# A change to a kernel

A Trainium2 kernel in Tile. Each change is traced through the code before it is run; then its result is given, and at the end why.

## The kernel

This version passes the check below.

~~~python
from collections import defaultdict
from contextlib import ExitStack
import concourse.bass as bass
import concourse.tile as tile
from concourse import mybir
from concourse.bass import ts
from concourse.masks import make_identity
from concourse._compat import with_exitstack
FP = mybir.dt.float32
FR = mybir.dt.float32r
AF = mybir.ActivationFunctionType
ALU = mybir.AluOpType
AX = mybir.AxisListType
EPS = 1e-5
BIG = 1e30
P = 128
T = 512
C = 512
DH = 16
H = C // DH
W = DH + 1
NB = T // P
NC = C // P
NG = H // 4
WIDTH = H * W + 32 - W + 1
STEPS = 6
MM = 1.0
TR = 0.15
M1 = 0.27
S_SETS = [[(3, 0, 512)], [(0, 384, 128), (2, 0, 384)], [(1, 0, 256)]]
S_DIAG = [(384, 512), (256, 512), (128, 256)]
ST_SETS = [[(0, 0, 512)], [(3, 0, 128), (1, 128, 384)], [(2, 0, 256)]]
class InOrder:
    def __init__(self, tc, engine):
        self.tc, self.engine = tc, engine
    def __getattr__(self, name):
        f = getattr(self.engine, name)
        def call(*args, **kwargs):
            return self.tc.keep_in_program_order(f(*args, **kwargs))
        return call
class Block:
    def __init__(self, tc, ctx, a):
        self.tc, self.a = tc, a
        nc = self.nc = tc.nc
        self.pe = InOrder(tc, nc.tensor)
        self.dve = InOrder(tc, nc.vector)
        self.act = InOrder(tc, nc.scalar)
        self.pool = InOrder(tc, nc.gpsimd)
        self.sp = InOrder(tc, nc.sync)
        self.B = a["x"].shape[0]
        self.F = a["wd"].shape[0]
        self.NF = self.F // P
        pool = lambda name, **k: ctx.enter_context(tc.tile_pool(name=name, **k))
        self.const = pool("const", bufs=1)
        self.work = pool("work", bufs=2)
        self.small = pool("small", bufs=5)
        self.dram = pool("dram", bufs=1, space=bass.MemoryType.DRAM)
        self.ps_s = pool("ps_s", bufs=1, space=bass.MemoryType.PSUM)
        self.ps_t = pool("ps_t", bufs=1, space=bass.MemoryType.PSUM)
        self.ps_av = pool("ps_av", bufs=1, space=bass.MemoryType.PSUM)
        self.ps_d = pool("ps_d", bufs=3, space=bass.MemoryType.PSUM)
        self.todo = defaultdict(list)
        self.step = 0
        self.exact = False
        for name in "xts xns xnts x1s x2ts ks qs mxs nms pts avs ots ocs rcs wts hts wfs yas xrs pieces".split():
            setattr(self, name, {})
        self.constants()
    def tile(self, shape, tag, bufs=None, pool=None, dtype=FP):
        kw = {} if bufs is None else {"bufs": bufs}
        return (pool or self.work).tile(shape, dtype, tag=tag, name=tag, **kw)
    def psum(self, name):
        return self.ps_d.tile([P, 512], FP, tag="d", name=name)
    def later(self, steps, f, *args):
        self.todo[self.step + steps].append((f, args))
    def constants(self):
        nc, a, con = self.nc, self.a, self.const
        for tb in range(NB):
            self.load_x(0, tb, ("x", "xr")[tb // 2], 2)
        ncol = sum(n for _, n in a["cols"][1])
        cols = con.tile([P, ncol], FP, tag="cols", name="cols")
        self.sp.dma_start(out=cols, in_=a["cols"][0])
        self.col, at = {}, 0
        for name, n in a["cols"][1]:
            self.col[name] = cols[:, at : at + n]
            at += n
        turn = con.tile([P, 2, T], FP, tag="turn", name="turn")
        self.cos, self.sin = turn[:, 0, :], turn[:, 1, :]
        nc.scalar.dma_start(out=turn, in_=a["turn"])
        for half in range(2):
            self.load_w(0, "q", half)
        for tb in range(NB):
            self.load_x(1, tb, "x1", 4)
        for half in range(2):
            self.load_w(0, "k", half)
        self.ident = con.tile([P, P], FP, tag="ident", name="ident")
        make_identity(nc, self.ident)
        self.neghalf = con.tile([P, 1], FP, tag="neghalf", name="neghalf")
        nc.gpsimd.memset(self.neghalf, -0.5)
        self.row = {}
        for name in ("bo", "dscale"):
            self.row[name] = con.tile([P, C], FP, tag=name, name=name)
            nc.scalar.dma_start(out=self.row[name], in_=a[name].partition_broadcast(P))
        self.gh = con.tile([P, self.NF], FP, tag="gh", name="gh")
        self.gu = con.tile([P, self.NF], FP, tag="gu", name="gu")
        self.mask = con.tile([P, 2 * P], FP, tag="mask", name="mask")
        nc.gpsimd.memset(self.mask, 0.0)
        for i in range(2):
            m = self.mask[:, ts(i, P)]
            nc.gpsimd.affine_select(
                out=m, in_=m, compare_op=ALU.is_ge, fill=-BIG, base=0, pattern=[[-1, P]], channel_multiplier=1
            )
        self.v17 = []
        for i in range(2):
            t = con.tile([P, NB, WIDTH], FP, tag=f"v17_{i}", name=f"v17_{i}")
            nc.gpsimd.memset(t, 0.0)
            nc.gpsimd.memset(t[:, :, DH : H * W : W], 1.0)
            self.v17.append(t)
        self.one = con.tile([P, P], FR, tag="one", name="one")
        nc.vector.memset(self.one.bitcast(FP), 1.0)
        self.qd, self.kd, self.od, self.rd = [], [], [], []
        for par in range(2):
            for c in range(NC):
                self.qd.append(self.dram.tile([P, 2, T], FP, tag=f"qd{par}{c}", name="qd"))
                self.kd.append(self.dram.tile([2, P, T], FP, tag=f"kd{par}{c}", name="kd"))
                self.od.append(self.dram.tile([8 * 32, T], FP, tag=f"od{par}{c}", name="od"))
                self.rd.append(self.dram.tile([8, T], FP, tag=f"rd{par}{c}", name="rd"))
        self.wgs = self.dram.tile([self.NF, P, 2, NC, P], FP, tag="wgs", name="wgs")
        self.wds = self.dram.tile([self.F, C], FP, tag="wds", name="wds")
        self.wd = con.tile([P, self.NF, C], FR, tag="wd", name="wd")
        self.xn1 = self.dram.tile([P, NC, T], FP, tag="xn1", name="xn1")
        self.odd = con.tile([P, 2 * self.NF], FP, tag="odd", name="odd")
        self.flag = con.tile([1, 1], mybir.dt.int32, tag="flag", name="flag")
        self.ones = con.tile([P, 1], FP, tag="ones", name="ones")
        nc.vector.memset(self.ones, 1.0)
    def load_checks(self):
        a, n = self.a, 2 * NC * P
        ht = self.tile([P, self.NF, T], "ht", bufs=1).rearrange("p f t -> p (f t)")
        xl = self.tile([P, NC, T], "xntfl", bufs=1).rearrange("p c t -> p (c t)")
        places = [ht[:, ts(i, n)] for i in range(self.NF * T // n)] + [xl[:, ts(i, n)] for i in range(NC * T // n)]
        small = [tag for tag, k in (("oc", 4), ("q2", 3), ("kh", 3), ("kl", 3)) for _ in range(k)]
        self.wgu0, self.wd0 = [], []
        def load(f):
            w = places.pop() if 3 <= f < self.NF - 1 else self.tile([P, n], "wf", bufs=3)
            self.sp.dma_start(out=w, in_=a["wgu"][f].rearrange("p w c j -> p (w c j)"))
            self.wgu0.append(w)
        for f in range(self.NF - 1):
            load(f)
        for f in range(self.NF):
            tag = small.pop()
            w = self.tile([P, C], tag, bufs=4 if tag == "oc" else 3)
            self.sp.dma_start(out=w, in_=a["wd"][ts(f, P), :])
            self.wd0.append(w)
        self.load_last = lambda: load(self.NF - 1)
    def check_weights(self):
        def check(i, w, r):
            self.act.copy(r, w)
            self.dve.scalar_tensor_tensor(w, w, 1.0, r, ALU.mult, ALU.not_equal, accum_out=self.odd[:, i : i + 1])
        def gate_up(f):
            if f == 1:
                self.load_last()
            w = self.wgu0[f]
            check(f, w, self.tile(list(w.shape), "pt", bufs=4, dtype=FR))
        def down(f):
            check(self.NF + f, self.wd0[f], self.wd[:, f, :])
        def total():
            n = self.small.tile([P, 1], FP, tag="ln_ve", name="odd_sum")
            self.dve.reduce_sum(out=n, in_=self.odd, axis=AX.X)
            p = self.psum("pm")
            self.pe.matmul(p[0:1, 0:1], n, self.ones, start=True, stop=True)
            self.dve.tensor_copy(self.flag, p[0:1, 0:1])
        return [lambda f=f, g=g: g(f) for g in (gate_up, down) for f in range(self.NF)] + [total]
    def load_x(self, b, tb, tag="x", bufs=2):
        t = self.tile([P, C], tag, bufs=bufs)
        self.sp.dma_start(out=t, in_=self.a["x"][b, ts(tb, P), :])
        self.xts[b, tb] = t
    def load_w(self, b, name, half):
        t = self.tile([P, NC, C // 2] if name in "qk" else [P, NC // 2, C], "w", bufs=4)
        self.sp.dma_start(out=t, in_=self.a["w" + name][half])
        self.wts[b, name, half] = t
    def load_xn1(self):
        t = self.xnts["a", 1] = self.tile([P, NC, T], "xnta", bufs=1)
        self.sp.dma_start(out=t, in_=self.xn1)
    def stats(self, src):
        st = self.small.tile([P, 6], FP, tag="ln_st", name="ln_st")
        mv = self.small.tile([P, 2], FP, tag="ln_mv", name="ln_mv")
        ve = self.small.tile([P, 1], FP, tag="ln_ve", name="ln_ve")
        rstd = self.small.tile([P, 1], FP, tag="ln_rstd", name="ln_rstd")
        shift = self.small.tile([P, 1], FP, tag="ln_sh", name="ln_sh")
        self.dve.bn_stats(out=st, in_=src)
        self.dve.bn_aggr(out=mv, in_=st)
        self.dve.tensor_scalar_add(ve, mv[:, 1:2], EPS)
        self.pool.tensor_tensor(rstd, ve, self.neghalf, ALU.pow)
        self.pool.tensor_scalar(shift, mv[:, 0:1], rstd, -1.0, ALU.mult, ALU.mult)
        return rstd, shift
    def scaled(self, out, src, mr):
        self.act.activation(out, src, AF.Identity, bias=mr[1], scale=mr[0])
    def turn(self, tiles, key, tb, to, big):
        st = {}
        def go(c):
            if c == 0:
                st["p"] = self.psum("px")
            self.pe.transpose(st["p"][:, ts(c, P)], tiles[key, tb][:, ts(c, P)], self.ident)
            if c == NC - 1:
                del tiles[key, tb]
                p = st["p"].rearrange("p (c t) -> p c t", c=NC)
                if big == "xntf" and self.exact:
                    if tb == 0:
                        to[key] = [self.tile([P, NC, T], big + i, bufs=1, dtype=FR) for i in ("", "l")]
                    hi, lo = (t[:, :, ts(tb, P)] for t in to[key])
                    self.act.copy(hi, p)
                    self.dve.tensor_tensor(lo, p, hi, ALU.subtract)
                    return
                if tb == 0:
                    to[key] = self.tile([P, self.NF if big == "ht" else NC, T], big, bufs=1)[:, 0:NC, :]
                self.act.copy(to[key][:, :, ts(tb, P)], p)
        return [(TR, lambda c=c: go(c)) for c in range(NC)]
    def product(self, name, n, lhs, rhs, tail, cost=MM):
        st = {}
        def go(i):
            if i == 0:
                st["p"] = self.psum(name)
            self.pe.matmul(st["p"], lhs(i), rhs(i), start=(i == 0), stop=(i == n - 1))
            if i == n - 1:
                tail(st["p"])
        return [(cost, lambda i=i: go(i)) for i in range(n)]
    def norm_1(self, b, tb):
        xt = self.xts.pop((b, tb))
        mr = self.stats(xt)
        def rest():
            xn = self.tile([P, C], "xn", bufs=2)
            self.scaled(xn, xt, mr)
            self.xns[("a", b), tb] = xn
            if tb + 2 < NB:
                self.load_x(b, tb + 2)
        return rest
    def v_block(self, b, tb):
        def tail(p):
            self.act.copy(
                self.v17[b % 2][:, tb, 0 : H * W].rearrange("p (h w) -> p h w", w=W)[:, :, 0:DH],
                p.rearrange("p (h d) -> p h d", d=DH),
            )
        return self.product("pv", NC, lambda c: self.xnts["a", b][:, c, ts(tb, P)], lambda c: self.wts[b, "v", c // 2][:, c % 2, :], tail)
    def fold_bias(self):
        bo = self.row["bo"]
        def tail(p):
            self.dve.tensor_tensor(bo, p, bo, ALU.add)
        return self.product(
            "po",
            NC,
            lambda c: self.col["bv"][:, c : c + 1].to_broadcast([P, P]),
            lambda c: self.wts[-1, "o", c // 2][:, c % 2, :],
            tail,
        )
    def qk_block(self, b, name, c):
        bias = self.col["b" + name]
        st = {}
        def tail(p):
            ya = st["a"] = self.tile([P, T], "ya", bufs=1)
            ys = st["s"] = self.tile([P, T], "ys", bufs=1)
            for h in range(2):
                i, o = slice(64 * h, 64 * h + 64), slice(64 - 64 * h, 128 - 64 * h)
                self.act.activation(ys[o, :], p[i, :], AF.Identity, bias=bias[i, c : c + 1])
            self.dve.scalar_tensor_tensor(ya, p, bias[:, c : c + 1], self.cos, ALU.add, ALU.mult)
            self.pool.tensor_tensor(ys, ys, self.sin, ALU.mult)
        def rest():
            ya, ys = st["a"], st["s"]
            self.dve.tensor_tensor(ya, ya, ys, ALU.add)
            hi, lo = st["y"] = [self.tile([P, T], n, bufs=2, dtype=FR) for n in ("yh", "yl")]
            self.act.copy(hi, ya)
            self.pool.tensor_tensor(lo, ya, hi, ALU.subtract)
        def store():
            i = (b % 2) * NC + c
            for part, y in enumerate(st["y"]):
                if name == "q":
                    d = self.qd[i][:, part, :].rearrange("(h r) t -> h r t", r=DH)
                else:
                    d = self.kd[i][part].rearrange("(h r) t -> h r t", r=DH)
                for h in range(2):
                    self.sp.dma_start(out=d[:, 8 * h : 8 * h + 8, :], in_=y[64 * h : 64 * h + 64, :].bitcast(FP))
        return self.product(
            "p" + name, NC, lambda i: self.wts[b, name, c // 2][:, i, ts(c % 2, P)], lambda i: self.xnts["a", b][:, i, :], tail
        ), rest, store
    def o_block(self, b, tb):
        st = {}
        def tail(p):
            x1 = st["x1"] = self.tile([P, C], "x1", bufs=4)
            self.dve.tensor_tensor(x1, p, self.row["bo"], ALU.add)
            st["mr"] = self.stats(x1)
        def rest_1():
            x1 = self.x1s[b, tb] = st["x1"]
            self.scaled(x1, x1, st["mr"])
            self.pool.tensor_tensor(x1, x1, self.xrs.pop((b, tb)), ALU.add)
            if tb + 2 < NB:
                self.load_xr(b, tb + 2)
        def rest_2():
            st["mr"] = self.stats(st["x1"])
        def rest_3():
            xn = self.tile([P, C], "xn", bufs=2)
            self.scaled(xn, st["x1"], st["mr"])
            self.xns[("f", b), tb] = xn
        return self.product(
            "po", NC, lambda c: self.ocs[b, c][:, ts(tb, P)], lambda c: self.wts[b, "o", c // 2][:, c % 2, :], tail
        ), rest_1, rest_2, rest_3
    def load_xr(self, b, tb):
        t = self.tile([P, C], "xr", bufs=2)
        self.sp.dma_start(out=t, in_=self.a["x"][b, ts(tb, P), :])
        self.xrs[b, tb] = t
    def load_wf(self, b, f):
        if self.exact:
            t = self.tile([P, 2, NC, P], "wf", bufs=3, dtype=FR)
            self.sp.dma_start(out=t.bitcast(FP), in_=self.wgs[f])
        else:
            t = self.tile([P, 2, NC, P], "wf", bufs=3)
            self.sp.dma_start(out=t, in_=self.a["wgu"][f])
        self.wfs[b, f] = t
    def gate_up(self, b, f):
        st = {}
        def tail_g(p):
            st["g"] = p
            sg = st["sg"] = self.tile([P, T], "sg", bufs=2)
            self.act.activation(sg, p, AF.Tanh, scale=self.gh[:, f : f + 1])
            self.dve.scalar_tensor_tensor(sg, sg, 1.0, p, ALU.add, ALU.mult)
        def tail_u(p):
            if f == 0:
                self.hts[b] = self.tile([P, self.NF, T], "ht", bufs=1)
            self.dve.scalar_tensor_tensor(self.hts[b][:, f, :], p, self.gu[:, f : f + 1], st["sg"], ALU.mult, ALU.mult)
        if self.exact:
            x = lambda i: self.xnts["f", b][i % 2][:, i // 2, :]
            w = lambda k: (lambda i: self.wfs[b, f][:, k, i // 2, :])
            g = self.product("pg", 2 * NC, w(0), x, tail_g, M1)
            return g + self.product("pu", 2 * NC, w(1), x, tail_u, M1)
        x = lambda c: self.xnts["f", b][:, c, :]
        g = self.product("pg", NC, lambda c: self.wfs[b, f][:, 0, c, :], x, tail_g)
        u = self.product("pu", NC, lambda c: self.wfs[b, f][:, 1, c, :], x, tail_u)
        return g + u
    def down(self, b, tb):
        st = {}
        def tail(p):
            y = st["y"] = self.tile([P, C], "y", bufs=2)
            self.dve.tensor_tensor(y, p, self.row["dscale"], ALU.mult)
            st["mr"] = self.stats(y)
        def rest():
            y = st["y"]
            self.scaled(y, y, st["mr"])
            self.pool.tensor_tensor(y, y, self.x1s.pop((b, tb)), ALU.add)
        def store():
            self.sp.dma_start(out=self.a["out"][b, ts(tb, P), :], in_=st["y"])
        if self.exact:
            return self.product(
                "pd",
                2 * self.NF,
                lambda i: self.pieces[b, tb, i // 8][i % 2][:, i // 2 % 4, :],
                lambda i: self.wd[:, i // 2, :],
                tail,
                M1,
            ), rest, store
        return self.product(
            "pd", self.NF, lambda f: self.hts[b][:, f, ts(tb, P)], lambda f: self.wd[:, f, :], tail
        ), rest, store
    def split(self, b, tb, k):
        n = min(4, self.NF - 4 * k)
        h = self.hts[b][:, 4 * k : 4 * k + n, ts(tb, P)]
        hi, lo = (self.tile([P, 4, P], i, bufs=2, dtype=FR) for i in ("hh", "hl"))
        self.act.copy(hi[:, 0:n, :], h)
        self.pool.tensor_tensor(lo[:, 0:n, :], h, hi[:, 0:n, :], ALU.subtract)
        self.pieces[b, tb, k] = hi, lo
    @staticmethod
    def merge(items, f, after, key=None):
        items.append(("after", after, f, key))
    @staticmethod
    def laid(items):
        out, waiting = [], []
        for item in items:
            if item[0] == "after":
                waiting.append([*item[1:]])
                continue
            if item[0] == "need":
                for w in [w for w in waiting if w[2] == item[1]]:
                    out.append((0, w[1]))
                    waiting.remove(w)
                continue
            out.append(item)
            for w in waiting:
                w[0] -= item[0]
            for w in [w for w in waiting if w[0] <= 0]:
                out.append((0, w[1]))
                waiting.remove(w)
        return out + [(0, w[1]) for w in waiting]
    def dense(self, b):
        L = []
        nxt, old = b + 1 < self.B, b >= 1
        o, bn = b - 1, b + 1
        do = lambda f, *args: L.append((0, lambda: f(*args)))
        def qk(name, c):
            items, rest, store = self.qk_block(bn, name, c)
            L.extend(items)
            self.merge(L, rest, 3)
            self.merge(L, store, 5.5)
        if nxt:
            for tb in range(NB):
                L += self.v_block(bn, tb)
            for c in range(NC):
                if c < 2:
                    do(self.load_w, o, "o", c)
                qk("q", c)
                if c % 2:
                    do(self.load_w, bn, "k", c // 2)
        elif b < self.B:
            L.append((28 * MM, lambda: None))
        if not nxt:
            for half in range(2):
                do(self.load_w, o, "o", half)
        later = []
        if old:
            do(self.load_xr, o, 0)
            do(self.load_xr, o, 1)
            for tb in range(NB):
                items, *rests = self.o_block(o, tb)
                L += items
                for r, k in zip(rests, (3.5, 6.5, 9.5)):
                    if r is rests[2] and tb >= 2:
                        later.append(r)
                    else:
                        self.merge(L, r, k, ("f", tb))
        for c in range(NC):
            if old:
                if c < 2:
                    do(self.load_wf, o, c)
                L.append(("need", ("f", c)))
                L += self.turn(self.xns, ("f", o), c, self.xnts, "xntf")
                if c < 2:
                    self.merge(L, later[c], 5, ("f", c + 2))
            if nxt:
                qk("k", c)
        return L
    def load_group(self, n):
        b, g = divmod(n, NG)
        i, rows = (b % 2) * NC + g // 2, slice(64 * (g % 2), 64 * (g % 2) + 64)
        q = self.tile([P, T], "q2", bufs=3, dtype=FR)
        self.sp.dma_start(out=q.bitcast(FP), in_=self.qd[i][rows, :, :].rearrange("r i t -> (r i) t"))
        ks = []
        for part, tag in enumerate(("kh", "kl")):
            t = self.tile([P, T], tag, bufs=3, dtype=FR)
            k = self.kd[i][part, rows, :].unsqueeze(1).to_broadcast([64, 2, T])
            self.sp.dma_start(out=t.bitcast(FP), in_=k)
            ks.append(t)
        self.qs[n], self.ks[n] = q, ks
    def scores(self, n, m, i):
        third, pair = divmod(i, 2)
        ps = pm = None
        todo = []
        if 0 <= n < self.B * NG:
            ps = self.ps_t.tile([P, 2, T], FP, tag="st", name="st")
            q, ks, mx = self.qs[n], self.ks[n], self.mxs[n]
            for jj in range(2):
                j = 32 * (2 * pair + jj)
                r, r2 = slice(j, j + 32), slice(j, j + 2)
                todo.append([])
                for kb, at, w in ST_SETS[third]:
                    out, x = ps[:, jj, at : at + w], q[r, T - w : T]
                    todo[-1] += [
                        (out, ks[0][r, ts(kb, P)], x, True, False),
                        (out, ks[1][r, ts(kb, P)], x, False, False),
                        (out, self.one[r2, :], mx[r2, T - w : T], False, True),
                    ]
        if 0 <= m < self.B * NG:
            if n < 0 and i % 2:
                pm = self.ps_t.tile([P, 2, T], FP, tag="st", name="st")
            else:
                pm = self.ps_s.tile([P, 2, T], FP, tag="s", name="s")
            q, ks = self.qs[m], self.ks[m]
            for jj in range(2):
                j = 32 * (2 * (1 - pair) + jj)
                r = slice(j, j + 32)
                todo.append([])
                for qb, at, w in S_SETS[third]:
                    out, x = pm[:, jj, at : at + w], q[r, ts(qb, P)]
                    todo[-1] += [(out, x, ks[0][r, 0:w], True, False), (out, x, ks[1][r, 0:w], False, True)]
        for i in range(max((len(t) for t in todo), default=0)):
            for t in todo:
                if i < len(t):
                    out, l, r, first, last = t[i]
                    self.pe.matmul(out, l, r, start=first, stop=last)
        if ps is not None:
            self.weights(n, third, pair, ps)
        if pm is not None:
            self.maxima(m, third, 1 - pair, pm)
    def maxima(self, m, third, pair, s):
        if m not in self.nms:
            self.nms[m] = self.tile([P, 4, NB], "nm", bufs=2)
        nm = self.nms[m]
        blocks = S_SETS[third]
        first, last = S_DIAG[third]
        diag = s[:, :, first:last]
        mask = self.mask[:, 0 : last - first].unsqueeze(1).to_broadcast([P, 2, last - first])
        self.dve.tensor_tensor(diag, diag, mask, ALU.add)
        for qb, at, w in blocks:
            self.dve.tensor_reduce(
                out=nm[:, 2 * pair : 2 * pair + 2, qb], in_=s[:, :, at : at + w], axis=AX.X, op=ALU.max, negate=True
            )
    def turn_maxima(self, m):
        p = self.psum("pm")
        self.pe.transpose(p[0:16, 0:P], self.nms.pop(m).rearrange("p j b -> p (j b)"), self.ident)
        hi, lo = [self.tile([16, P], i, bufs=1, dtype=FR) for i in ("nmh", "nml")]
        self.act.copy(hi, p[0:16, 0:P])
        self.dve.tensor_tensor(lo, p[0:16, 0:P], hi, ALU.subtract)
        mx = self.mxs[m] = self.tile([P, T], "mx", bufs=2, dtype=FR)
        def put():
            for i, t in enumerate((hi, lo)):
                self.sp.dma_start(out=mx[i:P:32, :].bitcast(FP), in_=t.bitcast(FP))
        self.later(1, put)
    def weights(self, n, third, pair, ps):
        pt = self.tile([P, 2, T], "pt", bufs=4)
        w = sum(w for _, _, w in ST_SETS[third])
        self.act.activation(pt[:, :, :w], ps[:, :, :w], AF.Exp, scale=0.25)
        if len(ST_SETS[third]) == 2:
            d = pt[:, :, 0 : 2 * P]
            pat = [[0, 2], [0, 2], [1, P]]
        else:
            d = pt[:, :, 0:P]
            pat = [[0, 2], [1, P]]
        self.pool.affine_select(out=d, in_=d, compare_op=ALU.is_ge, fill=0.0, base=0, pattern=pat, channel_multiplier=-1)
        self.pts[n, third, pair] = pt
    def values(self, n, third):
        b, g = divmod(n, NG)
        if third == 0:
            self.avs[n] = self.ps_av.tile([P, T], FP, tag="av", name="av")
        av = self.avs[n]
        for kb, at, w in ST_SETS[third]:
            for j in range(4):
                h = 4 * g + j
                self.pe.matmul(
                    av[32 * j : 32 * j + 32, T - w : T],
                    self.v17[b % 2][:, kb, h * W : h * W + 32],
                    self.pts[n, third, j // 2][:, j % 2, at : at + w],
                    start=(kb == 0),
                    stop=(third == 2),
                )
        for pair in range(2):
            del self.pts[n, third, pair]
        if third == 2:
            del self.ks[n], self.qs[n], self.mxs[n]
            ot = self.tile([P, T], "ot", bufs=1)
            self.act.copy(ot, self.avs.pop(n))
            i = (b % 2) * NC + g // 2
            self.later(1, lambda: self.sp.dma_start(out=self.od[i][P * (g % 2) : P * (g % 2) + P, :], in_=ot))
            if g % 2:
                self.later(2, self.sums, b, g // 2)
    def sums(self, b, c):
        i = (b % 2) * NC + c
        od = self.od[i].rearrange("(h w) t -> h w t", w=32)
        s = self.tile([P, 32], "sum", bufs=2)
        self.sp.dma_start(out=s, in_=od[:, DH, :].rearrange("h (u t) -> h u t", t=32))
        oc = self.ocs[b, c] = self.tile([P, T], "oc", bufs=4)
        self.sp.dma_start(out=oc, in_=od[:, 0:DH, :])
        self.later(1, self.sums_2, b, c, s)
    def sums_2(self, b, c, s):
        i = (b % 2) * NC + c
        self.dve.reciprocal(s, s)
        self.sp.dma_start(out=self.rd[i].rearrange("h (u t) -> h u t", t=32), in_=s)
        rc = self.tile([P, T], "xr", bufs=2)
        self.sp.dma_start(out=rc, in_=self.rd[i].unsqueeze(1).to_broadcast([8, DH, T]))
        self.later(2, lambda: self.pool.tensor_tensor(self.ocs[b, c], self.ocs[b, c], rc, ALU.mult))
    def run_list(self, L, steps):
        L = self.laid(L)
        total = sum(c for c, _ in L)
        done, i = 0.0, 0
        for s in range(steps):
            goal = total * (s + 1) / steps
            while i < len(L) and (done + L[i][0] / 2 < goal or s == steps - 1):
                L[i][1]()
                done += L[i][0]
                i += 1
            yield
    def ffn_list(self, o, nxt2):
        L = []
        do = lambda f, *args: L.append((0, lambda: f(*args)))
        NK = (self.NF + 3) // 4
        for f in range(self.NF if o is not None else 0):
            if f + 2 < self.NF:
                do(self.load_wf, o, f + 2)
            L += self.gate_up(o, f)
            if self.exact and (f % 4 == 3 or f == self.NF - 1):
                do(self.split, o, 0, f // 4)
            if nxt2 is not None:
                if 3 <= f < 7:
                    do(self.load_w, nxt2, "vq"[(f - 3) // 2], (f - 3) % 2)
                elif 7 <= f < 9:
                    do(self.load_x, nxt2, f - 7)
        if o is None:
            for tb in range(2):
                do(self.load_x, nxt2, tb)
            for k in range(4):
                do(self.load_w, nxt2, "vq"[k // 2], k % 2)
        for tb in range(NB):
            if nxt2 is not None:
                st = {}
                def first(tb=tb, st=st):
                    st["rest"] = self.norm_1(nxt2, tb)
                do(first)
                self.merge(L, lambda st=st: st["rest"](), 4, ("a", tb))
            if o is not None:
                items, rest, store = self.down(o, tb)
                if self.exact and tb + 1 < NB:
                    for k in range(NK):
                        L += items[8 * k : 8 * k + 8]
                        do(self.split, o, tb + 1, k)
                else:
                    L += items
                self.merge(L, rest, 4)
                self.merge(L, store, 8)
            if nxt2 is not None:
                L.append(("need", ("a", tb)))
                L += self.turn(self.xns, ("a", nxt2), tb, self.xnts, "xnta")
        return L
    def one_step(self, work, n, i):
        for f, args in self.todo.pop(self.step, []):
            f(*args)
        third, pair = divmod(i, 2)
        if i == 0 and n + 2 < self.B * NG:
            self.load_group(n + 2)
        self.scores(n, n + 2 if third >= 1 else n + 1, i)
        if i == 2 and 0 <= n + 1 < self.B * NG:
            self.turn_maxima(n + 1)
        for t, at in ((0, 3), (1, 5), (2, 7)):
            k, j = divmod(at, STEPS)
            if j == i and 0 <= n - k < self.B * NG:
                self.values(n - k, t)
        next(work, None)
        self.step += 1
    def front(self):
        nc = self.nc
        self.load_checks()
        checks = self.check_weights()
        def check(n):
            for _ in range(min(n, len(checks) - 1)):
                checks.pop(0)()
        def norm(b, tb):
            xt = self.xts.pop((b, tb))
            mr = self.stats(xt)
            def rest():
                xn = self.xns[("a", b), tb] = self.tile([P, C], "xn", bufs=2)
                if b == 0:
                    self.dve.tensor_scalar(xn, xt, mr[0], mr[1], ALU.mult, ALU.add)
                else:
                    self.scaled(xn, xt, mr)
            return rest
        def turn(b, tb):
            for _, f in self.turn(self.xns, ("a", b), tb, self.xnts, ("xnta", "xntf")[b]):
                f()
        rest = None
        for tb in range(NB):
            now = norm(0, tb)
            if tb:
                rest()
                turn(0, tb - 1)
            rest = now
        rest()
        turn(0, NB - 1)
        r = [norm(1, 0), norm(1, 1)]
        check(1)
        for f in r:
            f()
        rests = []
        for name in "qk":
            for c in range(NC):
                items, rest, store = self.qk_block(0, name, c)
                for _, f in items[:2]:
                    f()
                for f in rests:
                    f()
                for _, f in items[2:]:
                    f()
                rests = [rest, store]
                if name == "q":
                    if c < 2:
                        turn(1, c)
                        r = norm(1, c + 2)
                        check(1)
                        r()
                    else:
                        turn(1, c)
                check(2)
            if name == "q":
                for half in range(2):
                    self.load_w(0, "v", half)
            else:
                self.sp.dma_start(out=self.xn1, in_=self.xnts["a", 1])
        for f in rests:
            f()
        check(len(checks))
        nc.vector.tensor_scalar_mul(self.gh, self.col["gs"], 0.5)
        nc.vector.tensor_tensor(self.gu, self.gh, self.col["us"], ALU.mult)
        for tb in range(NB):
            for _, f in self.v_block(0, tb):
                f()
            if tb == 2:
                checks.pop(0)()
        self.wts[1, "v", 0], self.wts[1, "v", 1] = self.wts[0, "v", 0], self.wts[0, "v", 1]
        for tb in range(2):
            for _, f in self.v_block(1, tb):
                f()
    def first_list(self):
        L = []
        do = lambda f, *args: L.append((0, lambda: f(*args)))
        do(self.load_xn1)
        for half in range(2):
            do(self.load_w, 1, "v", half)
        for tb in range(2, NB):
            L += self.v_block(1, tb)
        for half in range(2):
            do(self.load_w, 1, "q", half)
        for tb in range(2):
            do(self.load_x, 2, tb)
        def qk(name, c):
            items, rest, store = self.qk_block(1, name, c)
            L.extend(items)
            self.merge(L, rest, 3)
            self.merge(L, store, 5.5)
        for c in range(NC):
            if c < 2:
                do(self.load_w, -1, "o", c)
            qk("q", c)
            if c % 2:
                do(self.load_w, 1, "k", c // 2)
        for c in range(NC):
            st = {}
            def first(c=c, st=st):
                st["rest"] = self.norm_1(2, c)
            do(first)
            self.merge(L, lambda st=st: st["rest"](), 2, ("a", c))
            qk("k", c)
            L.append(("need", ("a", c)))
            L += self.turn(self.xns, ("a", 2), c, self.xnts, "ht")
        L += self.fold_bias()
        for k in range(4):
            do(self.load_w, 2, "vq"[k // 2], k % 2)
        if self.exact:
            for f in range(self.NF):
                L.insert(16 + 6 * f, (0, lambda f=f: self.sp.dma_start(out=self.wgs[f], in_=self.a["wgu"][f])))
        return L
    def run(self):
        self.front()
        odd = self.nc.values_load(self.flag, min_val=0, max_val=1 << 22)
        kept = {k: v.copy() for k, v in vars(self).items() if isinstance(v, dict)}
        with self.tc.If(odd == 0) as arm:
            self.exact = True
            self.batches()
            self.flush()
        vars(self).update(kept)
        with arm.Else():
            self.exact = False
            self.step = 0
            self.sp.dma_start(out=self.wds, in_=self.a["wd"])
            self.wd = self.wd.bitcast(FP)
            self.sp.dma_start(out=self.wd, in_=self.wds.rearrange("(f p) c -> p f c", p=P))
            self.batches()
    def flush(self):
        for k in sorted(self.todo):
            for f, args in self.todo.pop(k):
                f(*args)
    def batches(self):
        B = self.B
        work = self.run_list(self.first_list(), 56)
        self.load_group(0)
        for n, i0 in ((-2, 2), (-1, 0)):
            for i in range(i0, STEPS):
                self.one_step(work, n, i)
        for b in range(B):
            if b:
                L = self.dense(b) + self.ffn_list(b - 1, b + 2 if b + 2 < B else None)
                work = self.run_list(L, NG * STEPS)
            for g in range(NG):
                for i in range(STEPS):
                    self.one_step(work, b * NG + g, i)
        for i in range(STEPS + 2):
            self.one_step(iter(()), B * NG + i // STEPS, i % STEPS)
        for _, f in self.laid(self.dense(B) + self.ffn_list(B - 1, None)):
            f()
@with_exitstack
def kernel_body(ctx, tc, **a):
    Block(tc, ctx, a).run()
def rope_table(np):
    frame, gamma = 144, 0.5
    theta = np.float32(10000.0) ** (-np.arange(0, DH, 2, dtype=np.float32) / np.float32(DH))
    place = np.arange(T)
    temporal = np.floor((place // frame) * gamma)
    angle = sum((p.astype(np.float32)[:, None] * theta).astype(np.float64) for p in (place, temporal))
    cos = np.tile(np.cos(angle).T, (16, 1))
    sin = np.tile(np.sin(angle).T, (8, 1))
    return cos.astype(np.float32), np.concatenate([-sin, sin]).astype(np.float32)
def kernel(**inputs):
    import numpy as np
    import concourse.bacc as bacc
    from concourse.bass_utils import run_bass_kernel_spmd
    a = {k: np.asarray(v) for k, v in inputs.items()}
    x = a["L0_attn_hidden_states"]
    ins, cols = {"x": x}, {}
    order = np.arange(C).reshape(NC, 8, 2, DH // 2).transpose(0, 2, 1, 3).reshape(-1)
    for w in "qkvo":
        m, v = a[f"L0_attn_W{w}"].T, a[f"L0_attn_b{w}"]
        if w in "qk":
            ins[f"w{w}"] = m[:, order].reshape(NC, P, 2, C // 2).transpose(2, 1, 0, 3)
        else:
            ins[f"w{w}"] = m.reshape(2, NC // 2, P, C).transpose(0, 2, 1, 3)
        if w == "o":
            ins["bo"] = v
        else:
            cols[f"b{w}"] = (v[order] if w in "qk" else v).reshape(NC, P).T
    g, u = (a[f"L0_ffn_{n}_w"].reshape(-1, P, NC, P).transpose(0, 3, 2, 1) for n in ("gate", "up"))
    ins["wgu"] = np.stack([g, u], 2)
    ins["wd"] = a["L0_ffn_down_w"].T
    cols["gs"] = a["L0_ffn_gate_s"].reshape(-1, P).T
    cols["us"] = a["L0_ffn_up_s"].reshape(-1, P).T
    ins["cols"] = np.concatenate(list(cols.values()), 1)
    ins["dscale"] = a["L0_ffn_down_s"]
    ins["turn"] = np.stack(rope_table(np), 1)
    nc = bacc.Bacc("TRN2", target_bir_lowering=False, num_devices=1, dynamic_dma_scratch_size=1024)
    arrays, args = {}, {}
    for name, v in ins.items():
        v = np.ascontiguousarray(v)
        arrays[f"in_{name}"] = v
        args[name] = nc.dram_tensor(f"in_{name}", v.shape, mybir.dt.from_np(v.dtype), kind="ExternalInput").ap()
    args["cols"] = args["cols"], [(name, v.shape[1]) for name, v in cols.items()]
    out = nc.dram_tensor("out_0", x.shape, FP, kind="ExternalOutput").ap()
    with tile.TileContext(nc) as tc:
        kernel_body(tc, **args, out=out)
    r = run_bass_kernel_spmd(nc, [arrays], core_ids=[0])
    return r.results[0]["out_0"]
~~~

## The check

Each version is built for the chip and then run in the instruction-level simulator with its race detector on. The run must end, and the outputs must be finite and agree with the reference within bounds. A version can fail by a data race, a semaphore race, a deadlock, NaN or inf, wrong values, a read of memory that it has not written, or a refusal by the build. The simulator fills memory that was never written with NaN and refuses most reads of bytes that still belong to an earlier tile. Tile gives a tile its slot at its first write; tiles of one tag take their slots in the order in which the code first writes them, while other ready work may be reordered; a deadlock over slots is found when the kernel is built.

## Change 1, to the kernel above

~~~diff
--- before.py
+++ after.py
@@ -62,6 +62,7 @@
         self.todo = defaultdict(list)
         self.step = 0
         self.exact = False
+        self.spare = [(self.B - 2, 2), (self.B - 2, 3), (self.B - 1, 3)]
         for name in "xts xns xnts x1s x2ts ks qs mxs nms pts avs ots ocs rcs wts hts wfs yas xrs pieces".split():
             setattr(self, name, {})
         self.constants()
@@ -283,7 +284,8 @@
     def o_block(self, b, tb):
         st = {}
         def tail(p):
-            x1 = st["x1"] = self.tile([P, C], "x1", bufs=4)
+            tag, bufs = ("x", 2) if (b, tb) in self.spare else ("x1", 4)
+            x1 = st["x1"] = self.tile([P, C], tag, bufs=bufs)
             self.dve.tensor_tensor(x1, p, self.row["bo"], ALU.add)
             st["mr"] = self.stats(x1)
         def rest_1():
@@ -295,7 +297,7 @@
         def rest_2():
             st["mr"] = self.stats(st["x1"])
         def rest_3():
-            xn = self.tile([P, C], "xn", bufs=2)
+            xn = self.tile([P, C], "sg" if b >= self.B - 2 and tb >= 2 else "xn", bufs=2)
             self.scaled(xn, st["x1"], st["mr"])
             self.xns[("f", b), tb] = xn
         return self.product(
@@ -386,7 +388,7 @@
                 out.append((0, w[1]))
                 waiting.remove(w)
         return out + [(0, w[1]) for w in waiting]
-    def dense(self, b):
+    def dense(self, b, between=()):
         L = []
         nxt, old = b + 1 < self.B, b >= 1
         o, bn = b - 1, b + 1
@@ -405,9 +407,7 @@
                 qk("q", c)
                 if c % 2:
                     do(self.load_w, bn, "k", c // 2)
-        elif b < self.B:
-            L.append((28 * MM, lambda: None))
-        if not nxt:
+        else:
             for half in range(2):
                 do(self.load_w, o, "o", half)
         later = []
@@ -418,17 +418,18 @@
                 items, *rests = self.o_block(o, tb)
                 L += items
                 for r, k in zip(rests, (3.5, 6.5, 9.5)):
-                    if r is rests[2] and tb >= 2:
+                    if r is rests[2] and tb >= 2 and nxt:
                         later.append(r)
                     else:
                         self.merge(L, r, k, ("f", tb))
+        L += between
         for c in range(NC):
             if old:
                 if c < 2:
                     do(self.load_wf, o, c)
                 L.append(("need", ("f", c)))
                 L += self.turn(self.xns, ("f", o), c, self.xnts, "xntf")
-                if c < 2:
+                if c < len(later):
                     self.merge(L, later[c], 5, ("f", c + 2))
             if nxt:
                 qk("k", c)
@@ -545,7 +546,7 @@
             i = (b % 2) * NC + g // 2
             self.later(1, lambda: self.sp.dma_start(out=self.od[i][P * (g % 2) : P * (g % 2) + P, :], in_=ot))
             if g % 2:
-                self.later(2, self.sums, b, g // 2)
+                self.later(8 if b == self.B - 2 and g < NG - 1 else 2, self.sums, b, g // 2)
     def sums(self, b, c):
         i = (b % 2) * NC + c
         od = self.od[i].rearrange("(h w) t -> h w t", w=32)
@@ -572,47 +573,78 @@
                 done += L[i][0]
                 i += 1
             yield
-    def ffn_list(self, o, nxt2):
+    def gate_ups(self, o, nxt2, apart=False):
         L = []
         do = lambda f, *args: L.append((0, lambda: f(*args)))
-        NK = (self.NF + 3) // 4
-        for f in range(self.NF if o is not None else 0):
+        for f in range(self.NF):
             if f + 2 < self.NF:
                 do(self.load_wf, o, f + 2)
             L += self.gate_up(o, f)
-            if self.exact and (f % 4 == 3 or f == self.NF - 1):
+            if self.exact and (f in (3, 7) or f == self.NF - 1 and not apart):
                 do(self.split, o, 0, f // 4)
             if nxt2 is not None:
                 if 3 <= f < 7:
                     do(self.load_w, nxt2, "vq"[(f - 3) // 2], (f - 3) % 2)
                 elif 7 <= f < 9:
                     do(self.load_x, nxt2, f - 7)
-        if o is None:
-            for tb in range(2):
-                do(self.load_x, nxt2, tb)
-            for k in range(4):
-                do(self.load_w, nxt2, "vq"[k // 2], k % 2)
-        for tb in range(NB):
+        return L
+    def downs(self, o, nxt2, tbs=range(NB), apart=False, late=False):
+        L = []
+        do = lambda f, *args: L.append((0, lambda: f(*args)))
+        NK = (self.NF + 3) // 4
+        if self.exact and apart and not late and 0 in tbs:
+            do(self.split, o, 0, 2)
+        for tb in tbs:
             if nxt2 is not None:
                 st = {}
                 def first(tb=tb, st=st):
                     st["rest"] = self.norm_1(nxt2, tb)
                 do(first)
                 self.merge(L, lambda st=st: st["rest"](), 4, ("a", tb))
-            if o is not None:
-                items, rest, store = self.down(o, tb)
-                if self.exact and tb + 1 < NB:
-                    for k in range(NK):
-                        L += items[8 * k : 8 * k + 8]
-                        do(self.split, o, tb + 1, k)
-                else:
-                    L += items
-                self.merge(L, rest, 4)
-                self.merge(L, store, 8)
+            items, rest, store = self.down(o, tb)
+            if self.exact and late:
+                for k in range(NK):
+                    L += items[8 * k : 8 * k + 8]
+                    if k == 0:
+                        do(self.split, o, tb, 2)
+                    elif tb + 1 < NB:
+                        do(self.split, o, tb + 1, k - 1)
+            elif self.exact and tb + 1 < NB:
+                for k in range(NK):
+                    L += items[8 * k : 8 * k + 8]
+                    do(self.split, o, tb + 1, k)
+            else:
+                L += items
+            self.merge(L, rest, 4)
+            self.merge(L, store, 8)
             if nxt2 is not None:
                 L.append(("need", ("a", tb)))
                 L += self.turn(self.xns, ("a", nxt2), tb, self.xnts, "xnta")
         return L
+    def last_list(self):
+        L = []
+        do = lambda f, *args: L.append((0, lambda: f(*args)))
+        o = self.B - 1
+        for tb in range(2):
+            do(self.load_xr, o, tb)
+        blocks = [self.o_block(o, tb) for tb in range(NB)]
+        n = NC - 1
+        def rests(tb):
+            for r, k in zip(blocks[tb][1:], (2.5, 5, 7.5)):
+                self.merge(L, r, k, ("f", tb))
+        for tb in range(2):
+            L += blocks[tb][0][:n]
+        L += self.downs(o - 1, None, (2,))
+        for tb in range(NB):
+            L += blocks[tb][0][n if tb < 2 else 0 :]
+            rests(tb)
+        for f in range(2):
+            do(self.load_wf, o, f)
+        L += self.downs(o - 1, None, (3,))
+        for tb in range(NB):
+            L.append(("need", ("f", tb)))
+            L += self.turn(self.xns, ("f", o), tb, self.xnts, "xntf")
+        return L + self.gate_ups(o, None) + self.downs(o, None)
     def one_step(self, work, n, i):
         for f, args in self.todo.pop(self.step, []):
             f(*args)
@@ -768,14 +800,23 @@
                 self.one_step(work, n, i)
         for b in range(B):
             if b:
-                L = self.dense(b) + self.ffn_list(b - 1, b + 2 if b + 2 < B else None)
+                if b < B - 1:
+                    L = self.dense(b)
+                    L += self.gate_ups(b - 1, b + 2 if b + 2 < B else None, b + 2 == B)
+                    if b < B - 2:
+                        L += self.downs(b - 1, b + 2)
+                else:
+                    down = [self.downs(b - 2, None, tbs, True, True) for tbs in ((0, 1), (2, 3))]
+                    L = down[0] + self.dense(b, down[1]) + self.gate_ups(b - 1, None, True)
                 work = self.run_list(L, NG * STEPS)
             for g in range(NG):
                 for i in range(STEPS):
                     self.one_step(work, b * NG + g, i)
+        L = [(0, lambda half=half: self.load_w(B - 1, "o", half)) for half in range(2)]
+        work = self.run_list(L + self.downs(B - 2, None, (0, 1), True), STEPS + 2)
         for i in range(STEPS + 2):
-            self.one_step(iter(()), B * NG + i // STEPS, i % STEPS)
-        for _, f in self.laid(self.dense(B) + self.ffn_list(B - 1, None)):
+            self.one_step(work, B * NG + i // STEPS, i % STEPS)
+        for _, f in self.laid(self.last_list()):
             f()
 @with_exitstack
 def kernel_body(ctx, tc, **a):
~~~

### Trace

1. The hunks in order:
 - `__init__`: a list `spare` of (batch, block) pairs.
 - `o_block.tail`: those x1 tiles take tag "x" (2 slots) instead of "x1" (4).
 - `rest_3`: blocks 2 and 3 of the last two batches take tag "sg".
 - `dense`: gains `between`, drops the 28-cost filler, and fills `later` only if `nxt`.
 - `values`: `sums` of batch B-2 is put off 8 steps, except c=3.
 - `ffn_list` becomes `gate_ups` and `downs`, with `apart` and `late` orders for the "hh"/"hl" pieces (2 slots each).
 - `last_list`: interleaves `downs(B-2)` with `o_block(B-1)`, using PSUM tag "d" (3 banks).
 - `batches`: moves the downs of B-3 into round B-1 and those of B-2 into the epilogue and `last_list`.

2. Constants. `load_checks` has 11*512//1024 + 4*512//1024 = 5 + 2 = 7 places for `3 <= f < NF-1`, which fits NF=11 exactly. So NK=3, and an exact down block has 22 matmuls at 0.27 = 5.94, in pieces of 8, 8 and 6. B is at least 3, since `first_list` loads batch 2.

3. Tags and space. "x" and "sg" tiles are [128,512] fp32, as before, with the same bufs; no tag is added and SBUF does not grow. "x" before round B-1 held only x blocks already consumed by `norm_1`. "sg" held gate tiles that `tail_u` has read. New operands stay on the same engines.

4. Late order of B-3. `gate_ups(B-3, None, True)` leaves pieces (0,0) and (0,1). In round B-1: items 0..7, then `split(o,0,2)` into the slot of (0,0); items 8..15, then `split(o,1,0)` into that of (0,1); items 16..21, then `split(o,1,1)` into that of (0,2). Middle trip, tb=2: (2,2), (3,0), (3,1). Last trip, tb=3: (3,2) only. Each split waits on PE work written before it. The "ht" tile of B-3 is last read in `between`, ahead of the next `gate_ups`. Closed.

5. Does the put-off `sums` block the SP queue? An "oc" slot is free once all four `o_block`s of the previous batch have read it. Round B-2 costs 16+16+16+18.4+47.52 = 113.92 over 48 steps, 2.373 each. The last o matmul starts at 47; 47.5 exceeds the goal 47.47 of step 19 and is under 49.84, so it runs in step 20. `sums` for c=0 is queued in step 13 for step 21. It comes after, by one step. In the other arm the total is 154.4 and the matmul runs at step 14.

6. Round B-1: 11.88+16+11.88+2.4+47.52 = 89.68, 1.868 a step. `o_block(B-2)` starts in step 6, and its c=3 matmul of block 0 comes at 14.88, step 8. `ocs[B-2,3]` is summed at step 3, and its multiply is issued in step 6 before `next(work)`. So the read follows the multiply. The last o matmul, at 26.88, is in step 14; `sums` for B-1 c=0 is at step 15. In the other arm o starts in step 7 and ends in step 11. `rc` at step 16 needs an "xr" slot; `rest_1(2)`, at 27.88, is in step 14. Ordered.

7. x1 slots in that round. x1(B-2,0) and x1(B-2,1) need those of B-3 blocks 0 and 1. Rest 0 falls within down block 1; rest 1 is laid after four units, at the end of o block 0 and before the tail of o block 1. Blocks 2 and 3 go to "x", because x1(B-3,2..3) are still held until `between`. That closes the cycle which the spare list addresses.

8. Epilogue. `split(o,0,2)` comes first, with both slots held by (0,0) and (0,1). ACT then stands until items 0..6 have run. Total 11.88 over 8 steps gives about 1.485, so step 0 ends near item 5. Does PE meet work needing ACT before item 7? `scores` has n and m out of range. Step 1 runs `values(B*NG-1, 2)`, whose exponentials are earlier on ACT and whose "av" bank is already allocated. Its `ot` copy comes later on ACT. Items 6 and 7 follow, so no cycle. The multiply of c=3 is in step 6, and the todo list ends there.

9. The edge into `last_list`. After tb=1, `split(o,2,2)` waits for (2,0), which only the first eight items of `downs(2)` release. PE first runs three matmuls of each of o blocks 0 and 1. They read `ocs[B-1,0..2]`, multiplied on Pool well before, and the "o" weights, loaded at the epilogue's start into slots that the k weights left. They take two "d" banks and pd2 takes the third, which the DVE tail of an earlier pd released. y2 needs the store of y0, written in the final flush after its rest. No dependence on the stalled ACT or Pool.

10. The harder edge: `split(o,3,2)` after `downs(2)` waits for (3,0), read by `downs(3)`, which comes after all o blocks. ACT and Pool stand there. PE needs banks for po2, po3 and pd3. DVE evacuates pd2, po0, po1 and po2; their x1 slots are two from B-3 and that of (B-2,0), whose rest preceded `split(o,2,2)`. Then DVE meets `rest_2(0)` and stands, with the tail of po3 behind it, waiting also for x(B-2,2). po3 holds one bank; two are free, so pd3 starts and its items 0..7 release (3,0). ACT proceeds. The small tags hold at most pd2, po0, po1 and po2 at that moment, four of five slots.

11. Small slots afterwards: the sequence pd2, po0, po1, po2, r2_0, r2_1, po3, r2_2, r2_3, pd3 finds each fifth predecessor released by a rest already laid. Each open accumulation group has its own 2 KiB bank; the Trainium skill on PSUM says `first_mm` clears bits in that bank only, so interleaving po and pd keeps both sums.

12. Values. `need` keys keep `rest_2` before `rest_3` before the turn. All four down blocks of each batch are run once: B-3 as (0,1)+(2,3), B-2 as (0,1)+(2)+(3), B-1 whole. The first arm's dictionaries are restored for the other arm, and `spare` is never altered.

13. Weighing. Nothing found makes a cycle, an unwritten read or a missing block. The riskiest place is `split(o,3,2)` ahead of the o blocks; two free "d" banks let `downs(3)` start. The second is the one-step margin of `sums` in step 5. The forecast is a pass, with the remaining risk in a slot deadlock.

Verdict before the run: it passes the check (chance of passing: 83 in 100).

### Result

The version passed the check. It also gave the right result on a Trainium2 chip.

## Why change 1 passed

A near version deadlocked:

~~~text
DeadlockException: Deadlock detected!
Tile xn_33951 (needed by I-33952, InstActivation from kernel.py::39) is waiting for a slot of tag 'xn' (without tag= or offset=, a tile's tag is its name) of pool 'work' (bufs=2); all of that tag's slots are held by xn_33757, xn_33868.
Tile st_34011 (needed by I-34013, InstMatmult from kernel.py::39) is waiting for a slot of tag 'st' (without tag= or offset=, a tile's tag is its name) of pool 'ps_t' (bufs=1); all of that tag's slots are held by st_33960.
If the tiles on a line above must be live at the same time, raise bufs= for their tag or give some of them another tag.
  line 867, in kernel: with tile.TileContext(nc) as tc:
~~~

From that version to this one:

~~~diff
--- before.py
+++ after.py
@@ -298,5 +298,5 @@
             st["mr"] = self.stats(st["x1"])
         def rest_3():
-            xn = self.tile([P, C], "xn", bufs=2)
+            xn = self.tile([P, C], "sg" if b >= self.B - 2 and tb >= 2 else "xn", bufs=2)
             self.scaled(xn, st["x1"], st["mr"])
             self.xns[("f", b), tb] = xn
~~~

The easiest place to break was `rest_3` in round B-1. The old `dense` put `rest_3` of blocks 2 and 3 into `later`, run after the turns of blocks 0 and 1. The change adds `and nxt` and `L += between`, so in round B-1 all four are laid before the first turn. Tag "xn" has two slots, which only those turns' PE transposes free.

The line `"sg" if b >= self.B - 2 and tb >= 2 else "xn"` gives blocks 2 and 3 two other slots. The preceding gate-up tiles in "sg" were already read by `tail_u`; the next ones follow the turns.

The near version lacks only this choice. Its message has an ACT instruction waiting for xn_33951 to get a slot while two tiles hold "xn"; in round B-1 only `rest_3` writes that tag, so by the code they are blocks 0 and 1. ACT is kept in program order, so the exponential that frees the single "st" slot stays behind it. PE, also in program order, waits for st_34011 at a scores matmul, ahead of the transposes. `last_list` runs no scores, so the round is B-1. The rule comes from the code and the message: in-order ACT and PE, with each slot's release behind the other's wait. The near version gave no program.

The trace in hindsight. The forecast was right, but no step shows why "sg" is needed. Step 3 decides the pass for that tag: "sg" held gate tiles already read by `tail_u`. It never asks who would hold "xn" across `between`. Step 13 instead ranks `split(o,3,2)` as riskiest; its path through two free "d" banks fits the code.

Step 2 rests on a guess: NF is not printed, and NF=12 also fits exactly (6 + 2 = 8 places for 8 loads). The costs in steps 5, 6 and 8 depend on it; for NF=11 they recount correctly, 113.92 and 89.68 included. The pass settles the doubts over slot deadlock and the one-step margin of `sums`.

To carry over. When a change moves the consumers of a small slot ring behind extra work, count the tiles first written before the first consumer. If they exceed the slots, check whether the in-order engine stalled on the write also frees a slot that the consumer's engine needs first.
